# A change to a kernel

A Trainium2 kernel in raw Bass. Each change is traced through the code before it is run; then its result is given, and at the end why.

## The inputs

From the reference program:

~~~python
kernel_name = 'mk_xattn_ffn_d4_seqx_r8_6f2d93'
~~~

The reference program's inputs, by name, type and shape:

~~~text
x: float32 [1, 1024, 128]
ctx_1024: float32 [1, 6404, 128]
mask_BxSxS2_bf1: bool [1, 1024, 6404]
L0_xattn_Wq: float32 [128, 128]
L0_xattn_bq: float32 [128]
L0_xattn_Wk: float32 [128, 128]
L0_xattn_bk: float32 [128]
L0_xattn_Wv: float32 [128, 128]
L0_xattn_bv: float32 [128]
L0_xattn_Wo: float32 [128, 128]
L0_xattn_bo: float32 [128]
L0_ffn_w_gate: float32 [128, 8]
L0_ffn_c_fc: float32 [8, 128, 384]
L0_ffn_c_proj: float32 [8, 192, 128]
L1_xattn_W_q: float32 [128, 128]
L1_xattn_b_q: float32 [128]
L1_xattn_W_k: float32 [128, 128]
L1_xattn_b_k: float32 [128]
L1_xattn_W_v: float32 [128, 128]
L1_xattn_b_v: float32 [128]
L1_xattn_W_out: float32 [128, 128]
L1_xattn_b_out: float32 [128]
L1_ffn_norm_w: float32 [128]
L1_ffn_router_w: float32 [128, 8]
L1_ffn_w1: float32 [8, 128, 256]
L1_ffn_w3: float32 [8, 128, 256]
L1_ffn_w2: float32 [8, 256, 128]
L2_xattn_Wq: float32 [128, 128]
L2_xattn_Wk: float32 [128, 128]
L2_xattn_Wv: float32 [128, 128]
L2_xattn_Wo: float32 [128, 128]
L2_ffn_router_w: float32 [128, 8]
L2_ffn_router_b: float32 [8]
L2_ffn_expert_up: float32 [8, 512, 128]
L2_ffn_expert_down: float32 [8, 128, 512]
L3_xattn_W_q: float32 [128, 128]
L3_xattn_b_q: float32 [128]
L3_xattn_W_k: float32 [128, 128]
L3_xattn_b_k: float32 [128]
L3_xattn_W_v: float32 [128, 128]
L3_xattn_b_v: float32 [128]
L3_xattn_W_o: float32 [128, 128]
L3_xattn_b_o: float32 [128]
L3_ffn_Wr: float32 [8, 128]
L3_ffn_br: float32 [8]
L3_ffn_Wl1: float32 [8, 128, 512]
L3_ffn_bl1: float32 [8, 512]
L3_ffn_Wl2: float32 [8, 256, 128]
L3_ffn_bl2: float32 [8, 128]
L3_ffn_biases_N: float32 [8]
~~~

## The kernel

This version passes the check below. Parts that the changes do not touch are left out, as marked.

~~~python
import math
from collections import deque, namedtuple
from contextlib import ExitStack
import concourse.bass as bass
from concourse import mybir
ALU = mybir.AluOpType
ACT = mybir.ActivationFunctionType
AX = mybir.AxisListType
F32 = mybir.dt.float32
F16 = mybir.dt.float16
U32 = mybir.dt.uint32
U16 = mybir.dt.uint16
U8 = mybir.dt.uint8
I32 = mybir.dt.int32
P = 128
D = 128
T = 1024
NT = T // P
KEYS = 6404
HEADS, DH = 16, 8
HG = 4
NG = HEADS // HG
ROWS = P // HG
STACK = 3 * DH
QB = 512
QT = QB // P
KT = -(-KEYS // P)
CH = 512
NCH = -(-KEYS // CH)
LAST = KT - 1
LEFT = KEYS - LAST * P
assert 0 < LEFT <= ROWS
EXPS = 2 * LAST + 1
VC = DH + 1
M_ROW = 3 * DH
M_SCALE = 64.0
SCALE = float(DH) ** -0.5
E = 8
CAPACITY = 512
MASKED = 32768.0
M_LEAST = -16384.0
PIECES = QT * HG
RING = 6
HALF_QB = QB // 2
CTX_RING = 2
CTX_FIRST = 8
# ... lines 47 to 53 stand in the diff
HID_RING = 2 * GELUS
ST = 2 * QB // P + E - 1
SLOTS = ST * P
FOURS = [range(i, min(i + 4, ST)) for i in range(0, ST, 4)]
NDIF = 2
KW = KEYS
HALVES = [[(qt, c, 2 * half + j) for c in range(2 * NDIF, NCH) for qt in range(QT) for j in range(2)] for half in range(2)]
BOTH = [[(qt, 2 * i + 1, 2 * half + j) for qt in range(QT) for i in range(NDIF) for j in range(2)] for half in range(2)]
APART = [[(qt, c, 2 * half + j) for c in range(2 * NDIF) for qt in range(QT) for j in range(2)] for half in range(2)]
ITEMS = HALVES[0] + HALVES[1] + BOTH[0] + BOTH[1] + APART[0] + APART[1]
FIRST_BOTH = len(HALVES[0] + HALVES[1])
FIRST_APART = FIRST_BOTH + len(BOTH[0] + BOTH[1])
DIFS_IN = [0 if p in (16, 23, 25) else NDIF for p in range(32)]
DIFS = [(qt, half, i) for qt in range(QT) for i in range(NDIF) for half in range(2)]
SPLITS = [x for c in range(NCH) for x in [(c, False)] + [(c // 2, True)] * (c % 2 and c < 2 * NDIF)]
MASK_N = KEYS * T // P // 2 // PIECES
assert MASK_N * 2 * PIECES * P == KEYS * T and 257 * MASK_N < 1 << 24
K_PIECES = [(a, min(a + 8, LAST)) for a in range(0, LAST, 8)]
PARTS = len(K_PIECES) + NDIF
FFN = [dict(fs=96, nk=2, gated=True, loops=1, alpha=1.0, beta=0.0),
       dict(fs=128, nk=2, gated=True, loops=2, alpha=1e-9, beta=1.0),
       dict(fs=128, nk=4, gated=False, loops=1, alpha=1.0, beta=0.0),
       dict(fs=128, nk=2, gated=True, loops=1, alpha=0.0, beta=1.0)]
def keys_of(kt):
    return min(P, KEYS - kt * P)
def halves_of(kt):
    return (0,) if kt == LAST else (0, 1)
def exp_no(p, kt, half):
    return EXPS * p + 2 * kt + half
def values_of_exp(e):
    return e // EXPS, e % EXPS // 2
def piece_end(i):
    return KEYS if i == len(K_PIECES) - 1 else K_PIECES[i][1] * P
def frees(p, i):
    if i == len(K_PIECES) - 1:
        return p, LAST, 0
    return p, 0 if i >= len(K_PIECES) else K_PIECES[i][1] - 1, 1
def split_of(i):
    return SPLITS.index((i - len(K_PIECES), True) if i >= len(K_PIECES) else (piece_end(i) // CH - (i < len(K_PIECES) - 1), False))
def chunk_of(c):
    return min(CH, KEYS - c * CH)
def chunk(c):
    return slice(c * CH, c * CH + chunk_of(c))
def difference(i):
    return slice(KW + i * CH, KW + i * CH + CH)
def both_of(d):
    qt, half, i = DIFS[d]
    return [ITEMS.index((qt, 2 * i + 1, 2 * half + j)) for j in range(2)]
def is_both(i):
    return FIRST_BOTH <= i < FIRST_APART
def column_of(i):
    c = ITEMS[i][1]
    return c if c >= 2 * NDIF else c // 2 + NDIF * (c % 2)
def difs_of(p):
    return [d for d in range(len(DIFS)) if DIFS[d][2] < DIFS_IN[p]]
def singles_of(p, half):
    n, apart = len(HALVES[0]), FIRST_APART + half * len(APART[0])
    return [i for i in range(apart, apart + len(APART[0])) if ITEMS[i][1] >= 2 * DIFS_IN[p]] + list(range(half * n, half * n + n))
def items_of(p):
    return singles_of(p, 0) + singles_of(p, 1) + [i for d in difs_of(p) for i in both_of(d)]
def dif_before(p, d):
    before = [x for x in difs_of(p) if x < d]
    if before:
        return p, before[-1]
    left = [q for q in range(p) if softmax(phase(q)[0]) and DIFS_IN[q]]
    return (left[-1], difs_of(left[-1])[-1]) if left else None
ITEM_DIF = {i: d for d in range(len(DIFS)) for i in both_of(d)}
def split_behind(c):
    return SPLITS.index((c // 2, True)) if c < 2 * NDIF else SPLITS.index((c, False))
def ctx_ring(l):
    return CTX_RING if l else CTX_FIRST
def split_ring(l):
    return 2 if l else FIRST_SPLITS
def split_slot(l, n):
    return n % split_ring(l)
def tiles_of(c):
    return range(4 * c, min(4 * c + 4, KT))
def softmax(l):
    return l != 2
def unit(u):
# ... lines 134 to 148 left out
def maxima_before(p):
    p -= 1
    while p >= 0 and not softmax(phase(p)[0]):
# ... lines 152 to 179 left out
DMAS = dict(kload=4, ctx=1, win=1, wout=1, scat=4, xload=1, yput=1, yget=4, kput=3, wattn=5, wo=2, wffn=2, out=1, mload=1, krows=4, rest=14, zero=1)
# ... lines 181 to 195 left out
    what, key = s.what, s.key
    if what == "up":
        return not by_dve(*key[:2])
    return what in ("score", "dif") or what == "kv" and key[0] < 3 or what == "qproj" and key[0] in (-2, -1, 0, 1, 2, 5)
# ... lines 200 to 209 left out
class Order:
    def __init__(self, steps):
# ... lines 212 to 217 left out
        for s in steps:
# ... lines 219 to 235 left out
            if in_pairs(s):
                i = ring.pop(0)
                ring.append(i)
# ... lines 239 to 243 left out
            if (s.what, s.key) in held:
                k = held.pop((s.what, s.key))
                idle.append((self.bank[k], (s.what, s.key)))
# ... lines 247 to 251 left out
    def dma_name(self, s):
# ... lines 253 to 258 left out
        if s.what in ("xload", "yget"):
            return f"d_{s.what}{s.key[2]}"
        if s.what in ("win", "wout"):
# ... lines 262 to 268 left out
    def sem(self, what, *key):
        return self.where[what, key][:2] if (what, key) in self.where else (None, 0)
    def before(self, what, *key):
        name, n, k = self.where[what, key]
        return n - k
def kv_steps(l):
    out = []
    for c in range(NCH):
        out.append(Step("SP", "ctx", (l, c)))
        out.append(Step("PE", "kv", (l, c, 0)))
        out.append(Step("DVE", "kc", (l, c)) if l == 3 else Step("ACT", "kc", (l, c)))
        new = [n for n, (i, pair) in enumerate(SPLITS) if (2 * i + 1 if pair else i) == c]
        out += [Step("POOL", "ksplit", (l, n)) for n in new]
        out.append(Step("PE", "kv", (l, c, 1)))
        out.append(Step("DVE", "vc", (l, c)) if l == 3 else Step("ACT", "vc", (l, c)))
# ... lines 284 to 296 left out
def pass_steps(u, lp):
# ... lines 298 to 300 left out
    by = "DVE" if by_dve(u, lp) or l == 3 else "ACT"
# ... lines 302 to 308 left out
    out += [Step("POOL", "scat", (u, lp, c)) for c in range(2)]
# ... lines 310 to 318 left out
    for j in range(ST + n):
        if j < ST:
            if j % 4 == 2 and j // 4 + 1 < len(FOURS):
                out += turned(j // 4 + 1)
            out.append(Step("PE", "up", (u, lp, j)))
            if f["gated"]:
                out += [Step(by, "agc", (u, lp, j)), Step("ACT", "tanh", (u, lp, j))]
            else:
                out.append(Step(by, "upc", (u, lp, j)))
            out += next_fetch()
        if j >= n:
# ... lines 330 to 332 left out
            if k % 4 == 3 or k == ST - 1:
                out.append(Step("SP", "yput", (u, lp, k // 4)))
# ... lines 335 to 340 left out
    out += [Step("POOL", "yget", (u, lp, c)) for c in range(2)]
    out += [Step("DVE", "ysum", (u, lp, c)) for c in range(2)]
    return out
def finish_steps(u):
    l, b = unit(u)
    out = []
    if u >= 0:
# ... lines 348 to 352 left out
        if l == 1:
            out.append(Step("POOL", "zcopy", (u,)))
        for lp in range(FFN[l]["loops"]):
# ... lines 356 to 359 left out
        if l == 1:
            out.append(Step("POOL", "zadd", (u,)))
# ... lines 362 to 365 left out
    else:
        out.append(Step("SP", "out", (b,)))
    return out
def loads(u):
    l, b = unit(u)
    out = []
    if b:
        if l + 2 < 4:
            out += [Step("SP", "wattn", (l + 2,)), Step("DVE", "bqs", (l + 2,))]
        if l + 1 < 4:
            out.append(Step("SP", "wo", (l + 1,)))
        out.append(Step("SP", "wffn", (l,)))
        if l == 3:
            out.append(Step("DVE", "b2s", (l,)))
# ... lines 380 to 382 left out
HOLD = dict(
# ... lines 384 to 389 left out
    POOL=dict(gatea=0.65, gateb=1.45, ksplit=1.82, fill=0.56, zcopy=0.56, var=0.16, rstd=1.0, square=1.0, scale=1.0, center=1.0, win=1.3, wout=1.3,
              scat=5.2, yget=5.2, rexp=0.3),
# ... lines 392 to 396 left out
def steps_before(s):
    w, key = s.what, s.key
# ... lines 399 to 477 left out
    lp = key[1]
# ... lines 479 to 490 left out
    before = pass_before(u, lp)
    if w == "scat":
        return [("slotc", (u, lp))] + ([("xload", (*before, len(FOURS) - 1))] if before else [])
    if w == "xload":
        return [("scat", (u, lp, 1)), ("qadd", (u - 1, NG - 1))] + ([("yput", (*before, len(FOURS) - 1))] if before else [])
# ... lines 496 to 518 left out
    if w == "yget":
        return [("yput", (u, lp, len(FOURS) - 1)), ("slotc", (u, lp))]
    if w == "ysum":
        return [("yget", key), ("routed", (u, lp))] + [("badd", (u, lp))] * (l == 3)
# ... lines 523 to 538 left out
class Plan:
    def __init__(self, units):
        self.before = {}
# ... lines 542 to 544 left out
        self.after = [p + 1 for p in phases if p + 1 < 32 and softmax(phase(p + 1)[0])]
# ... lines 546 to 583 left out
    def next_maxima(self):
        left = [p for p in self.after if self.p is None or p > self.p]
        self.p = left[0] if left else None
        if left:
# ... lines 588 to 590 left out
    def ready(self, s):
        name, t = (s.what, s.key), 0.0
        if name not in self.before:
            self.before[name] = [k for k in steps_before(s) if k in self.todo]
        for k in self.before[name]:
# ... lines 596 to 599 left out
    def event(self, t):
        self.events.append(t)
    def finished(self, s, t):
        self.done[s.what, s.key] = t
        self.out.append(s)
        self.event(t)
        k = s.what, s.key
        if k in self.holds:
# ... lines 608 to 610 left out
            else:
                self.side.append((i, t))
    def engines(self):
        more = True
        while more:
            more = False
            for e in ("ACT", "DVE", "POOL", "SP"):
                while self.free[e] <= self.t:
# ... lines 619 to 668 left out
    def take_bank(self, s):
        if in_pairs(s):
            i = self.ring.pop(0)
            self.ring.append(i)
# ... lines 673 to 721 left out
        if s.what in ("up", "kv", "qproj"):
# ... lines 723 to 731 left out
    def choose(self):
# ... lines 733 to 761 left out
        if dif and (score is None or self.prefer_dif()):
            half = DIFS[dif.key[1]][1]
            start = max(self.start("row", 2 * half + j) for j in range(2))
            if start <= self.t + EPS:
                self.take_bank(dif)
                self.row(dif, (2 * half, 2 * half + 1), start)
                self.heads["ACT"][ATTEND].append(Step("ACT", "relu", dif.key))
                for i in both_of(dif.key[1]):
                    self.both[half].append(i)
# ... lines 771 to 774 left out
        if score:
            left = score.key[1] == LAST
            start = self.start("full") if left else max(self.start("row", 2 * score.key[2] + j) for j in range(2))
            if start <= self.t + EPS:
# ... lines 779 to 781 left out
                if left:
# ... lines 783 to 785 left out
                self.heads["ACT"][ATTEND].append(Step("ACT", "exp", score.key))
# ... lines 787 to 802 left out
        if self.p is not None and len(self.side) > reserved and self.side[0][1] <= self.t and not self.widening:
# ... lines 804 to 814 left out
            if best:
# ... lines 816 to 820 left out
                if free or starving or self.mode == "row" and not av:
                    if start <= self.t + EPS:
# ... lines 823 to 825 left out
                        self.heads["DVE"][ATTEND].append(Step("DVE", "red", s.key))
# ... lines 827 to 857 left out
    def advance(self, left):
        while len(self.scores) > left:
# ... lines 860 to 909 left out
def opening_steps():
    out = []
    def queries(u, at):
# ... lines 913 to 915 left out
        for s in finish_steps(u):
            at += gaps[s.what]
            out.append((at, s))
# ... lines 919 to 922 left out
    for c in range(NCH):
# ... lines 924 to 928 left out
        if c + CTX_FIRST < NCH:
            out.append((at + 1.1, Step("SP", "ctx", (0, c + CTX_FIRST))))
        out += [(at + 2, Step("SP", "kput", (0, n))) for n in new]
        if c % 2 or c == NCH - 1:
            out.append((at + 5, Step("SP", "kload", (0, c // 2))))
        if c % 2 and c < 2 * NDIF:
            out.append((at + 5, Step("SP", "kload", (0, len(K_PIECES) + c // 2))))
# ... lines 936 to 951 left out
    out.sort(key=lambda x: x[0])
# ... lines 953 to 955 left out
        self.engine, self.sem, self.seen = engine, sem, {}
# ... lines 957 to 961 left out
    def __init__(self, engine, sem, n=0):
        self.engine, self.sem, self.n, self.first = engine, sem, n, n
# ... lines 964 to 970 left out
def build(nc, A, out):
    ctx = ExitStack()
    with ctx:
# ... lines 974 to 1071 left out
        names = ["score", "exp", "av", "mx", "red", "bgP", "bgA", "bgV", "bgG",
                 *(f"d_k{i}" for i in range(2 * PARTS)), "d_mask0", "d_mask1", *(f"d_ctx{i}" for i in range(CTX_FIRST)), *(f"d_w{i}" for i in range(W_RING)),
                 *(f"d_xload{i}" for i in range(len(FOURS))), "d_scat", "d_yput", "d_yget0", "d_yget1", "d_zero",
# ... lines 1075 to 1077 left out
        sem = {n: ctx.enter_context(nc.semaphore("s_" + n)) for n in names}
# ... lines 1079 to 1085 left out
        def left(h):
# ... lines 1087 to 1112 left out
        def values(o, l, c):
# ... lines 1114 to 1119 left out
            if c == NCH - 1:
                for h in range(HG):
                    yield (Vleft[l % 2][left(h), :, :].rearrange("p (g h) c -> p g h c", h=HG)[:, :, h, 0:DH],
                           bank[left(h), 3 * P:4 * P].rearrange("p (g h c) -> p g h c", g=NG, h=HG)[:, :, h, :])
# ... lines 1124 to 1127 left out
        def tensor(o):
# ... lines 1129 to 1139 left out
            for s in o.of("PE"):
# ... lines 1141 to 1308 left out
                elif s.what == "kv":
# ... lines 1310 to 1315 left out
                    else:
# ... lines 1317 to 1320 left out
                        if c == NCH - 1:
                            for h in range(HG):
                                last = pe.matmul(bank[left(h), 3 * P:4 * P], context(l, c)[:, chunk_of(c) - LEFT:chunk_of(c)], Wv[l % 2][:],
                                                 start=True, stop=True)
                    last.then_inc(sem["bgP"], 1)
        def scalar(o):
            own = Waiter(act, sem)
            for s in o.of("ACT"):
# ... lines 1329 to 1339 left out
                elif s.what == "relu":
                    p, d = s.key
                    own.wait_ge(*o.sem("dif", p, d))
                    if dif_before(p, d):
                        q, before = dif_before(p, d)
                        for i in both_of(before):
# ... lines 1346 to 1418 left out
        def vector(o):
            own = Waiter(dve, sem)
            full = [P, QT, E]
            for s in o.of("DVE"):
# ... lines 1423 to 1445 left out
                elif s.what == "mflag":
                    before = o.before("mflag")
                    own.wait_ge(*o.sem("msum", PIECES - 1))
                    dve.tensor_reduce(mflag[:, 0:1], msum[:], AX.X, ALU.min).then_inc(sem["bgV"], 1)
                    dve.wait_ge(sem["bgV"], before + 1)
# ... lines 1451 to 1499 left out
                elif s.what == "routea":
                    u, lp = s.key
                    l = unit(u)[0]
                    v = Chain(dve, sem["bgV"], o.before("routea", u, lp))
# ... lines 1504 to 1524 left out
                elif s.what == "routef":
                    v = Chain(dve, sem["bgV"], o.before("routef", *s.key))
# ... lines 1527 to 1529 left out
                elif s.what == "routeg":
                    v = Chain(dve, sem["bgV"], o.before("routeg", *s.key))
# ... lines 1532 to 1534 left out
                elif s.what == "routeh":
                    v = Chain(dve, sem["bgV"], o.before("routeh", *s.key))
# ... lines 1537 to 1539 left out
                elif s.what == "routej":
                    v = Chain(dve, sem["bgV"], o.before("routej", *s.key))
# ... lines 1542 to 1544 left out
                elif s.what == "routek":
                    v = Chain(dve, sem["bgV"], o.before("routek", *s.key))
# ... lines 1547 to 1549 left out
                elif s.what == "routel":
                    v = Chain(dve, sem["bgV"], o.before("routel", *s.key))
# ... lines 1552 to 1554 left out
                elif s.what == "routec":
                    v = Chain(dve, sem["bgV"], o.before("routec", *s.key))
# ... lines 1557 to 1561 left out
                elif s.what == "slota":
                    u, lp = s.key
                    v = Chain(dve, sem["bgV"], o.before("slota", u, lp))
# ... lines 1565 to 1573 left out
                elif s.what == "slotb":
                    v = Chain(dve, sem["bgV"], o.before("slotb", *s.key))
# ... lines 1576 to 1580 left out
                elif s.what == "slotc":
                    v = Chain(dve, sem["bgV"], o.before("slotc", *s.key))
# ... lines 1583 to 1589 left out
                elif s.what == "slotd":
                    v = Chain(dve, sem["bgV"], o.before("slotd", *s.key))
# ... lines 1592 to 1597 left out
                elif s.what == "routed":
                    u, lp = s.key
                    l, b = unit(u)
                    v = Chain(dve, sem["bgV"], o.before("routed", u, lp))
# ... lines 1602 to 1639 left out
                elif s.what == "ksplit":
# ... lines 1641 to 1644 left out
                    before = o.before("ksplit", l, n)
                    own.wait_ge(*o.sem("kc", l, 2 * c + 1 if pair else c))
                    if pair:
                        own.wait_ge(*o.sem("ksplit", l, n - 1))
                        dve.tensor_tensor(k, k, kb32[:, 1, :], ALU.subtract).then_inc(sem["bgV"], 1)
                        before += 1
                        dve.wait_ge(sem["bgV"], before)
                    if n >= FIRST_SPLITS:
                        own.wait_ge(*o.sem("kput", l, n - FIRST_SPLITS))
                    dve.tensor_copy(hi, k).then_inc(sem["bgV"], 1)
                    dve.wait_ge(sem["bgV"], before + 1)
                    dve.tensor_tensor(lo, k, hi, ALU.subtract).then_inc(sem["bgV"], 1)
                elif s.what == "kc":
                    l, c = s.key
                    w = chunk_of(c)
                    own.wait_ge(*o.sem("kv", l, c, 0))
                    own.wait_ge(*(o.sem("ksplit", l, split_behind(c - 2)) if c >= 2 else o.sem("ksplit", l - 1, len(SPLITS) - 1)))
                    dve.tensor_scalar(kb32[:, c % 2, 0:w], bank_of(o, "kv", l, c, 0)[:, 0:w], bk[l % 2][:], None, ALU.add).then_inc(sem["bgV"], 1)
                elif s.what == "vc":
                    l, c = s.key
                    own.wait_ge(*o.sem("kv", l, c, 1))
                    for dst, src in values(o, l, c):
                        last = dve.tensor_copy(dst, src)
                    last.then_inc(sem["bgV"], 1)
                elif s.what == "upc":
                    u, lp, j = s.key
                    own.wait_ge(*o.sem("up", u, lp, j))
                    own.wait_ge(*o.sem("down", u, lp, j - HID_RING))
                    dve.tensor_copy(hid[:, j % HID_RING, :], bank_of(o, "up", u, lp, j)).then_inc(sem["bgV"], 1)
                elif s.what == "drain":
                    p, = s.key
                    own.wait_ge(*o.sem("av", p, KT - 1, 1))
                    own.wait_ge(*o.sem("oT", p - 1))
                    dve.tensor_copy(oS[:], AV[:]).then_inc(sem["bgV"], 1)
                elif s.what == "oflipc":
                    own.wait_ge(*o.sem("oflip", *s.key))
                    dve.tensor_copy(xnT[:], bank_of(o, "oflip", *s.key)).then_inc(sem["bgV"], 1)
                elif s.what == "xTc":
                    own.wait_ge(*o.sem("xT", *s.key))
                    dve.tensor_copy(xnT[:], bank_of(o, "xT", *s.key)).then_inc(sem["bgV"], 1)
                elif s.what == "gTc":
                    u, lp, i = s.key
                    n = len(FOURS[i]) * P
                    own.wait_ge(*o.sem("gT", u, lp, i))
                    dve.tensor_copy(xgT[:, 4 * i * P:4 * i * P + n], bank_of(o, "gT", u, lp, i)[:, 0:n]).then_inc(sem["bgV"], 1)
                elif s.what == "qsplit":
                    u, g = s.key
                    l = u // 2 + 1
                    bank = bank_of(o, "qproj", u, g)
                    own.wait_ge(*o.sem("qproj", u, g))
                    own.wait_ge(*o.sem("bqs", l))
                    dve.tensor_scalar(q16[:, g, :], bank, gamma, bq[l % 2][:, 1, g:g + 1], ALU.mult, ALU.add)
                    dve.tensor_scalar(q32[:, g, :], bank, beta, bq[l % 2][:, 0, g:g + 1], ALU.mult, ALU.add).then_inc(sem["bgV"], 1)
                elif s.what == "yc":
                    u, lp, j = s.key
                    own.wait_ge(*o.sem("down", u, lp, j))
                    dve.tensor_copy(xg[:, j, :], bank_of(o, "down", u, lp, j)[:, 0:D]).then_inc(sem["bgV"], 1)
                elif s.what == "ysum":
                    u, lp, c = s.key
                    x = state_of(u)
                    own.wait_ge(*o.sem("yget", u, lp, c))
                    own.wait_ge(*o.sem("routed", u, lp))
                    own.wait_ge(*(o.sem("ysum", u, lp, 0) if c else o.sem("badd", u, lp)))
                    for t in range(QT):
                        i = QT * c + t
                        last = dve.scalar_tensor_tensor(x[:, t, :], y12[:, i, :], w12[:, i:i + 1], x[:, t, :], ALU.mult, ALU.add)
                    last.then_inc(sem["bgV"], 1)
                elif s.what == "badd":
                    u, lp = s.key
                    x = state_of(u)
                    own.wait_ge(*o.sem("bias", u, lp))
                    dve.tensor_tensor(x, x, bank_of(o, "bias", u, lp).rearrange("p (t d) -> p t d", d=D), ALU.add).then_inc(sem["bgV"], 1)
                elif s.what == "bqs":
                    l, = s.key
                    own.wait_ge(*(o.sem("wattn", l) if l > 1 else o.sem("rest", 0)))
                    for j, factor in enumerate((beta, gamma)):
                        dve.tensor_scalar(bq[l % 2][:, j, :], bqr[l % 2][:], factor, None, ALU.mult).then_inc(sem["bgV"], 1)
                elif s.what == "b2s":
                    own.wait_ge(*o.sem("wffn", 3))
                    dve.tensor_scalar(b2d, b2, 2.0, None, ALU.mult).then_inc(sem["bgV"], 1)
        def gpsimd(o):
# ... lines 1726 to 1735 stand in the diff
                    l, b, g = phase(p)
                    own.wait_ge(*o.sem("score", p - 3, LAST, 0))
                    own.wait_ge(*o.sem("qadd", unit_of(p) - 2, g))
                    pool.tensor_copy(QP[p % 3][:], Qst[:, g, block(b)]).then_inc(sem["bgG"], 1)
                elif s.what == "bvadd":
                    u, = s.key
                    l = unit(u)[0]
                    own.wait_ge(*o.sem("norm", end_of(u)))
                    own.wait_ge(*o.sem("wo", l))
                    tok = o_tok[:, u % 2, :, :]
                    pool.tensor_tensor(tok, tok, broadcast(bvo[l % 2][:, 0, :].unsqueeze(1), full), ALU.add).then_inc(sem["bgG"], 1)
                elif s.what == "boadd":
                    u, = s.key
                    l, b = unit(u)
                    x = xs[:, tiles(b), :]
                    own.wait_ge(*o.sem("wo", l))
                    pool.tensor_tensor(x, x, broadcast(bvo[l % 2][:, 1, :].unsqueeze(1), full), ALU.add).then_inc(sem["bgG"], 1)
                elif s.what == "center":
                    u, tag = s.key
                    own.wait_ge(*o.sem("mean", u, tag))
                    if u == -1:
                        own.wait_ge(*o.sem("xT", -2, "a"))
                    pool.tensor_tensor(xn[:], xs[:, tiles(u % 2), :], broadcast(stat[:, 3, :].unsqueeze(2), full), ALU.subtract).then_inc(sem["bgG"], 1)
                elif s.what == "square":
                    u, tag = s.key
                    x = zs if tag[0] == "r" else xn
                    if tag == "r0":
                        own.wait_ge(*o.sem("zcopy", u))
                    elif tag == "r1":
                        own.wait_ge(*o.sem("ysum", u, 0, 1))
                    else:
                        own.wait_ge(*o.sem("center", u, tag))
                    pool.tensor_tensor(sq, x[:], x[:], ALU.mult).then_inc(sem["bgG"], 1)
                elif s.what == "var":
                    eps = 1e-6 if s.key[1][0] == "r" else 1e-5
                    own.wait_ge(*o.sem("sumsq", *s.key))
                    pool.tensor_scalar(stat[:, 1, :], stat[:, 0, :], 1.0 / D, eps, ALU.mult, ALU.add).then_inc(sem["bgG"], 1)
                elif s.what == "rstd":
                    own.wait_ge(*o.sem("var", *s.key))
                    pool.tensor_tensor(stat[:, 3, :], stat[:, 1, :], minus_half[:], ALU.pow).then_inc(sem["bgG"], 1)
                elif s.what == "scale":
                    u, tag = s.key
                    x = zs if tag[0] == "r" else xn
                    own.wait_ge(*o.sem("rstd", u, tag))
                    pool.tensor_tensor(xn[:], x[:], broadcast(stat[:, 3, :].unsqueeze(2), full), ALU.mult).then_inc(sem["bgG"], 1)
                elif s.what == "weight":
                    u, tag = s.key
                    own.wait_ge(*o.sem("wffn", 1))
                    own.wait_ge(*o.sem("scale", u, tag))
                    pool.tensor_tensor(xn[:], xn[:], broadcast(normw[:].unsqueeze(1), full), ALU.mult).then_inc(sem["bgG"], 1)
                elif s.what == "zcopy":
                    own.wait_ge(*o.sem("scale", *s.key, "f"))
                    pool.tensor_copy(zs[:], xn[:]).then_inc(sem["bgG"], 1)
                elif s.what == "zadd":
                    u, = s.key
                    x = xs[:, tiles(u % 2), :]
                    own.wait_ge(*o.sem("ysum", u, last_pass(u), 1))
                    pool.tensor_tensor(x, x, zs[:], ALU.add).then_inc(sem["bgG"], 1)
                elif s.what == "scat":
                    u, lp, c = s.key
                    own.wait_ge(*o.sem("slotc", u, lp))
                    own.wait_ge(*(o.sem("weight", u, f"r{lp}") if unit(u)[0] == 1 else o.sem("scale", u, "f")))
# ... lines 1798 to 1805 stand in the diff
                    u, lp, j = s.key
                    w, f = o.wslot[s.what, s.key], FFN[unit(u)[0]]
                    n = 4 * f["fs"] + 4 * (unit(u)[0] == 3) if s.what == "win" else f["nk"] * D
                    own.wait_ge(*o.sem("slotd", u, lp))
# ... lines 1810 to 1824 stand in the diff
                    u, lp, j = s.key
                    fs = FFN[unit(u)[0]]["fs"]
                    a, g = ag[0:fs, j % 2, 0:2 * P], ag[0:fs, j % 2, 2 * P:4 * P]
                    own.wait_ge(*o.sem("agc", u, lp, j))
                    own.wait_ge(*o.sem("tanh", u, lp, j))
                    pool.tensor_tensor(a, a, g, ALU.mult).then_inc(sem["bgG"], 1)
                elif s.what == "gateb":
                    u, lp, j = s.key
                    fs = FFN[unit(u)[0]]["fs"]
                    t = tb[0:fs, j % 2, :]
                    own.wait_ge(*o.sem("tanh", u, lp, j))
                    pool.tensor_scalar(t, t, 1.0, None, ALU.add).then_inc(sem["bgG"], 1)
                    own.wait_ge(*o.sem("down", u, lp, j - H_RING))
                    pool.wait_ge(sem["bgG"], o.before("gateb", u, lp, j) + 1)
                    pool.tensor_tensor(hT[0:fs, j % H_RING, :], t, ag[0:fs, j % 2, 0:2 * P], ALU.mult).then_inc(sem["bgG"], 1)
                elif s.what == "rexp":
                    own.wait_ge(*o.sem("routeh", *s.key))
                    pool.tensor_tensor(t2[:], e_s[:], t1[:], ALU.pow).then_inc(sem["bgG"], 1)
                elif s.what == "qadd":
                    u, g = s.key
                    own.wait_ge(*o.sem("qsplit", u, g))
                    pool.tensor_tensor(Qst[:, g, block(u % 2)], q32[:, g, :], q16[:, g, :], ALU.add).then_inc(sem["bgG"], 1)
                elif s.what == "ksplit":
                    l, n = s.key
                    c, pair = SPLITS[n]
                    hi, lo = halves(l, n)
                    w = CH if pair else chunk_of(c)
                    k = kb32[:, 0 if pair else c % 2, 0:w]
                    before = o.before("ksplit", l, n)
                    own.wait_ge(*o.sem("kc", l, 2 * c + 1 if pair else c))
                    if pair:
                        own.wait_ge(*o.sem("ksplit", l, n - 1))
                        pool.tensor_tensor(k, k, kb32[:, 1, 0:w], ALU.subtract).then_inc(sem["bgG"], 1)
                        before += 1
                        pool.wait_ge(sem["bgG"], before)
                    if l:
                        own.wait_ge(*(o.sem("kput", l, n - 2) if n >= 2 else o.sem("kput", l - 1, len(SPLITS) - 1 - n)))
                    elif n >= FIRST_SPLITS:
                        own.wait_ge(*o.sem("kput", 0, n - FIRST_SPLITS))
                    pool.tensor_copy(hi[:, 0:w], k).then_inc(sem["bgG"], 1)
                    pool.wait_ge(sem["bgG"], before + 1)
                    pool.tensor_tensor(lo[:, 0:w], k, hi[:, 0:w], ALU.subtract).then_inc(sem["bgG"], 1)
        def wattn(l, done, queue=sp):
            for dst, src in ((bqr, "bq"), (bk, "bk"), (Wk, "Wk"), (Wv, "Wv"), (Wq, "Wq")):
                queue.dma_start(dst[l % 2][:], A[f"{src}{l}"]).then_inc(done, 16)
        def wo(l, done):
            sp.dma_start(Wo[l % 2][:], A[f"Wo{l}"]).then_inc(done, 16)
            sp.dma_start(bvo[l % 2][:], A[f"bvo{l}"].partition_broadcast(P)).then_inc(done, 16)
        def sync(o):
            own = Waiter(sp, sem)
            for s in o.of("SP"):
                if s.what == "kload":
                    p, i = s.key
                    l, b, g = phase(p)
                    done = sem[f"d_k{PARTS * (p % 2) + i}"]
                    cols = slice(K_PIECES[i][0] * P, piece_end(i)) if i < len(K_PIECES) else difference(i - len(K_PIECES))
                    last = split_of(i)
                    own.wait_ge(*o.sem("score", *frees(p - 2, i)))
                    own.wait_ge(*o.sem("kput", l, max(last - 1, 0)))
                    own.wait_ge(*o.sem("kput", l, last))
                    for h in range(HG):
                        rows_in = slice(ROWS * h, ROWS * h + STACK)
                        sp.dma_start(K[p % 2][rows_in, cols], kst[l % 2, g, h, :, cols]).then_inc(done, 16)
                        if i == len(K_PIECES) - 1:
                            sp.dma_start(Kleft[p % 2][rows_in, left(h)], kst[l % 2, g, h, :, KEYS - LEFT:KEYS]).then_inc(done, 16)
                elif s.what == "krows":
                    i, = s.key
                    for h in range(HG):
                        sp.dma_start(K[i][ROWS * h + STACK:ROWS * h + ROWS, :], A["krows"]).then_inc(sem["d_krows"], 16)
                elif s.what == "rest":
                    wattn(1, sem["d_rest"])
                    wo(0, sem["d_rest"])
                    for dst, src in ((upper, A["upper"]), (ones, A["ones"])):
                        sp.dma_start(dst[:], src).then_inc(sem["d_rest"], 16)
                    for dst, src in ((iota, A["iota"]), (fours, A["fours"]), (lower, A["lower"]), (tile_no, A["tile_no"])):
                        sp.dma_start(dst[:], src.partition_broadcast(P)).then_inc(sem["d_rest"], 16)
                    sp.dma_start(row_no[:], A["row_no"]).then_inc(sem["d_rest"], 16)
                elif s.what == "mload":
                    i, = s.key
                    if i >= 2:
# ... lines 1905 to 1922 left out
                elif s.what == "xload":
                    u, lp, i = s.key
                    own.wait_ge(*o.sem("scat", u, lp, 1))
# ... lines 1926 to 2140 left out
        def clear_left(i):
            rows = 3 + i * (1 + HG)
            pool.memset(Vleft[i][:], 0.0).then_inc(sem["row"], 1)
            for h in range(HG):
                pool.wait_ge(sem["row"], rows + h)
                pool.memset(Vleft[i][left(h), :, :].rearrange("p (g h) c -> p g h c", h=HG)[:, :, h, DH:VC], 1.0).then_inc(sem["row"], 1)
# ... lines 2147 to 2257 left out
~~~

## The check

Each version is built for the chip and then run in the instruction-level simulator with its race detector on. The run must end, and the outputs must be finite and agree with the reference within bounds. A version can fail by a data race, a semaphore race, a deadlock, NaN or inf, wrong values, a read of memory that it has not written, or a refusal by the build. The simulator fills memory that was never written with NaN and refuses most reads of bytes that still belong to an earlier tile.

## Change 1, to the kernel above

~~~diff
--- before.py
+++ after.py
@@ -47,7 +47,6 @@
 DVE_SPLITS = 4
 FIRST_SPLITS = 4
 W_RING = 6
-IN_FLIGHT = 1
 W_LEN = 516
 H_RING = 4
 GELUS = 3
@@ -1726,10 +1725,10 @@
             own = Waiter(pool, sem)
             full = [P, QT, D]
             under_way = deque()
-            def landed_before(name, n):
-                if len(under_way) == IN_FLIGHT:
+            def landed_before(what, key, left):
+                while len(under_way) > left:
                     own.wait_ge(*under_way.popleft())
-                under_way.append((name, n))
+                under_way.append(o.sem(what, *key))
             for s in o.of("POOL"):
                 if s.what == "fill":
                     p, = s.key
@@ -1798,8 +1797,8 @@
                     if pass_before(u, lp):
                         for i in range(len(FOURS)):
                             own.wait_ge(*o.sem("xload", *pass_before(u, lp), i))
+                    landed_before("scat", s.key, 0)
                     for t in range(QT):
-                        landed_before("d_scat", o.before("scat", u, lp, c) + 16 * (t + 1))
                         to = bass.IndirectOffsetOnAxis(ap=slot[:, QT * c + t:QT * c + t + 1], axis=0)
                         pool.indirect_dma_start(xslot, to, xn[:, t, :], None).then_inc(sem["d_scat"], 16)
                 elif s.what in ("win", "wout"):
@@ -1810,15 +1809,15 @@
                     if fetch_before(s.what, s.key):
                         used, k = fetch_before(s.what, s.key)
                         own.wait_ge(*o.sem(used, *k))
-                    landed_before(*o.sem(s.what, *s.key))
+                    landed_before(s.what, s.key, 1)
                     at = bass.IndirectOffsetOnAxis(ap=widx[:, j:j + 1], axis=0)
                     pool.indirect_dma_start(W[:, w, 0:n], None, A[f"{s.what}{unit(u)[0]}"], at).then_inc(sem[f"d_w{w}"], 16)
                 elif s.what == "yget":
                     u, lp, c = s.key
                     own.wait_ge(*o.sem("slotc", u, lp))
                     own.wait_ge(*o.sem("yput", u, lp, len(FOURS) - 1))
+                    landed_before("yget", s.key, 0)
                     for t in range(QT):
-                        landed_before(f"d_yget{c}", o.before("yget", u, lp, c) + 16 * (t + 1))
                         at = bass.IndirectOffsetOnAxis(ap=slot[:, QT * c + t:QT * c + t + 1], axis=0)
                         pool.indirect_dma_start(y12[:, QT * c + t, :], None, yslot, at).then_inc(sem[f"d_yget{c}"], 16)
                 elif s.what == "gatea":
~~~

### Trace

1. The diff, in its order.
 - The constant `IN_FLIGHT = 1` is removed.
 - `landed_before(name, n)` becomes `landed_before(what, key, left)`. It drains `under_way` to `left` entries, then appends the pair `o.sem(what, *key)`.
 - `scat`: the call moves from inside `for t in range(QT)` to before it, with left 0. It touches `d_scat`, `xslot`, `slot` and `xn`.
 - `win`/`wout`: left becomes 1. It touches `d_w0..5`, `W` and `widx`.
 - `yget`: the call moves before the loop, with left 0. It touches `d_yget0/1`, `y12`, `yslot` and `slot`.

2. Names and types. Do the new deque entries have the form the waiter takes? The old fetch line was `landed_before(*o.sem(s.what, *s.key))`, and it unpacked into `(name, n)`. `sem` returns `self.where[what, key][:2]`, so the appended tuple is again (name, count). `"scat", s.key` becomes `o.sem("scat", u, lp, c)`, and `where` is keyed by `(what, key)` with key a tuple, so it matches. The parameter `left` shadows the function `left(h)` only inside the helper, which never calls it. No printed line still names `IN_FLIGHT`; the unprinted ones cannot be checked.

3. Counts for scatter. `DMAS` has `scat=4`, and QT = 512/128 = 4, so each step adds 4 × 16 = 64 to `d_scat`. First step (c=0): `before` is 0 and `sem` is 64. The old form waited for 16, 32 and 48 between the DMAs. The new form queues (d_scat, 64), then issues t = 0..3 with no wait.
 Step c=1 drains the deque, waits for `d_scat >= 64`, and issues four more up to 128. In a later pass, the previous `yget` is drained first, then the four are issued.

4. Can a wait on `d_scat` be met by the wrong increments? The DMA page warns that two DMAs sharing a semaphore make intermediate values ambiguous. The waits now in use are 64, 128 and so on. At 64 only the first four DMAs have been issued, since the second batch is issued after that wait, so 64 needs all four in full. The intermediate waits at 16, 32 and 48, which would have been ambiguous with four in flight, are exactly the ones removed. `xload` waits on `scat(u, lp, 1)`, the full second batch, and that follows the first.

5. `d_yget{c}`: four DMAs, total 64 per (u, lp, c). The c=0 batch goes on `d_yget0`, and c=1 drains it before issuing on `d_yget1`. The next pass's c=0 batch comes after a `scat` that drained everything. `ysum` waits on the full count for its own c. No partial value is waited for.

6. `d_w{w}`: is one incremented again while a wait on it is open? Trip by trip, fetch 0 finds the deque holding the (drained or pending) scatter of c=1. With left 1 it may keep that one entry, so scatter c=1 (four DMAs) and fetch 0 can be in flight together: five. Fetch 1 pops the scatter and waits for 128. Fetch 2 pops fetch 0. In the middle, fetch j pops fetch j-2. The last fetches leave two entries.
 With `W_RING = 6`, one slot's semaphore is reused only after Pool has popped its earlier entry, provided allocation cycles through the ring. The `fetch_before` wait on the reader `used` also stands. Each slot has its own semaphore, so two fetches in flight do not mix counts.

7. Memory of the fetches. `W[:, w, 0:n]` for two consecutive fetches lies in different `w`; the reader wait guards overwriting. Both read `widx` columns and weights in DRAM, which are reads only. A scatter still in flight beside a fetch touches `xslot`, `xn` and `slot`, which are disjoint from those.

8. Did a removed wait protect a later writer? The old form waited for all DMAs but the newest, so the last scatter, fetch and gather already relied on readers downstream. For scatter: the next writer of `xn` reaches it through `xload` and the pass chain, which need `d_scat` 128; that covers t = 0..3 of both steps. For `slot` the final readers are the gathers, closed by `ysum` on both c values. For `widx` at the next `slotd`, PE must have consumed each fetched slot by name. The printed part of `steps_before` agrees on `scat` and `yget`; the PE and `slotd` bodies are left out.

9. `yget` destinations: `y12[:, QT * c + t, :]` with c=0 gives rows 0..3, c=1 gives 4..7, all disjoint. The source `yslot` is only read, after `yput` of the last four. Four in flight are harmless.

10. Scatter destinations are the sharpest place. Four indirect writes into `xslot` now have nothing between them, and the DMA page says DMAs on one queue are not ordered. Do they write the same rows? `slot` holds eight columns, 2 × 512 = 1024 entries, into `SLOTS = 15 * 128 = 1920` rows. The worst padding over 8 experts is 8 + 7 = 15 tiles, which is the value of ST, so each (token, choice) has room for its own row.
 `CAPACITY` equals the 512 tokens of a block, so one expert cannot exceed it within a block and no shared overflow row is suggested. The slot arithmetic itself is left out. If rows are distinct, byte-exact checking finds no overlap. A detector that counts an indirect write as the whole of `xslot` would report write against write for t=0 and t=1; nothing printed settles which it does.

11. Descriptor space: one scatter is 128 rows of at least 256 B, about 8 pairs per SDMA engine plus completion. Four scatters plus a fetch come to roughly 45 per engine. The carveout is 8 KiB on 16 partitions per side, 131072 B, or 8192 descriptors of 16 B and about 512 per engine. There is ample room, so the overflow hang the debugging page lists is not reached.

12. Deadlock: could draining block Pool on something behind it? Each entry is a DMA that Pool has already issued, and such a DMA waits on nothing. The new waits at `scat` and `yget` also end without help from another engine. Pool is otherwise held less than before. Schedule planning does not use these waits in the printed lines.

13. Weighing. Semaphore counts, buffers, operands and progress all close. The riskiest new access is scatter t+1 into `xslot` beside scatter t, closed by the distinct rows that `ST = 2 * QB // P + E - 1` makes room for. What remains is a coarse view of indirect writes, which would show as a data race, or an unprinted use of the removed constant. The forecast is a pass, with a data race as the main alternative.

Verdict before the run: it passes the check (chance of passing: 68 in 100).

### Result

The version passed the check.

## Why change 1 passed

A near version failed with a semaphore race:

~~~text
SemaphoreRace: Pool (I-57420) waits for semaphore $147 s_d_scat >= 16, which can be met by Pool (I-57414) (incremented it to 16) and also by Pool (I-57417) (incremented it to 32): on hardware the wait may pass after either.
~~~

From that version to this one:

~~~diff
--- before.py
+++ after.py
@@ -48,5 +48,4 @@
 FIRST_SPLITS = 4
 W_RING = 6
-IN_FLIGHT = 2
 W_LEN = 516
 H_RING = 4
@@ -1727,8 +1726,8 @@
             full = [P, QT, D]
             under_way = deque()
-            def landed_before(name, n):
-                if len(under_way) == IN_FLIGHT:
+            def landed_before(what, key, left):
+                while len(under_way) > left:
                     own.wait_ge(*under_way.popleft())
-                under_way.append((name, n))
+                under_way.append(o.sem(what, *key))
             for s in o.of("POOL"):
                 if s.what == "fill":
@@ -1799,6 +1798,6 @@
                         for i in range(len(FOURS)):
                             own.wait_ge(*o.sem("xload", *pass_before(u, lp), i))
+                    landed_before("scat", s.key, 0)
                     for t in range(QT):
-                        landed_before("d_scat", o.before("scat", u, lp, c) + 16 * (t + 1))
                         to = bass.IndirectOffsetOnAxis(ap=slot[:, QT * c + t:QT * c + t + 1], axis=0)
                         pool.indirect_dma_start(xslot, to, xn[:, t, :], None).then_inc(sem["d_scat"], 16)
@@ -1811,5 +1810,5 @@
                         used, k = fetch_before(s.what, s.key)
                         own.wait_ge(*o.sem(used, *k))
-                    landed_before(*o.sem(s.what, *s.key))
+                    landed_before(s.what, s.key, 1)
                     at = bass.IndirectOffsetOnAxis(ap=widx[:, j:j + 1], axis=0)
                     pool.indirect_dma_start(W[:, w, 0:n], None, A[f"{s.what}{unit(u)[0]}"], at).then_inc(sem[f"d_w{w}"], 16)
@@ -1818,6 +1817,6 @@
                     own.wait_ge(*o.sem("slotc", u, lp))
                     own.wait_ge(*o.sem("yput", u, lp, len(FOURS) - 1))
+                    landed_before("yget", s.key, 0)
                     for t in range(QT):
-                        landed_before(f"d_yget{c}", o.before("yget", u, lp, c) + 16 * (t + 1))
                         at = bass.IndirectOffsetOnAxis(ap=slot[:, QT * c + t:QT * c + t + 1], axis=0)
                         pool.indirect_dma_start(y12[:, QT * c + t, :], None, yslot, at).then_inc(sem[f"d_yget{c}"], 16)
~~~

The easiest place to break is `d_scat`, where one semaphore serves several scatters in flight. The DMA page supplies the rule: when two DMAs in flight share a semaphore, a later DMA's increments can fill an earlier one's count.

The near version had `IN_FLIGHT = 2` and, inside `for t in range(QT)`, appended `o.before("scat", u, lp, c) + 16 * (t + 1)`. On a first scatter step that issued t=0 and t=1 before t=2 waited for 16. The message shows this: I-57420 waits for 16, which I-57414 (to 16) or I-57417 (to 32) can meet.

Here `landed_before("scat", s.key, 0)` stands before the loop and appends `o.sem(what, *key)`. The four scatters go out with no wait between them. The only count waited for is the step's total: 64 first, then 128. At 64 just four DMAs of 16 have been issued, so all must have landed. The drain to 0 keeps the next four from starting earlier.

The gathers on `d_yget0` and `d_yget1` follow the same pattern. A fetch keeps one earlier entry, which may be a whole scatter step, and its increments go to its own `d_w{w}`. The old kernel used per-DMA counts safely because `IN_FLIGHT = 1` left only one DMA in flight.

The trace in hindsight. Steps 3 and 4 decided it: they move the wait to 64 and show that only the first four scatters can supply it. Step 4 also names the removed waits at 16, 32 and 48 as ambiguous with several in flight, which is the near version's message at 16. Step 5 does the same for the gathers.



Step 10 left open whether the detector takes an indirect write as all of `xslot`. The pass shows that it reported no conflict, but not whether through distinct rows or through how it models the write. Step 6 assumed the `W` slots cycle, and step 8 rested on `slotd` and PE code left out. The simulator's pass reports no fault there; the chip was not run.

To carry over. When more indirect DMAs that share a semaphore are allowed in flight, list every count waited for and check that each increment the wait does not count is ordered after that wait or after the increments it counts.
